# A change to a kernel

A Trainium2 kernel in raw Bass. Each change is traced through the code before it is run; then its result is given, and at the end why.

## The inputs

From the reference program:

~~~python
kernel_name = 'mk_cond_resid_d2_seqx_r8_403dd4'
~~~

The reference program's inputs, by name, type and shape:

~~~text
x: float32 [8, 128, 512]
itok_B_0_23: int32 [8]
itok_B_2_6: int32 [8]
L0_cond_W: float32 [512, 512]
L0_cond_b: float32 [512]
L0_cond_lora_As: float32 [32, 512, 16]
L0_cond_lora_Bs: float32 [32, 16, 512]
L1_cond_W_gate: float32 [1376, 512]
L1_cond_W_up: float32 [1376, 512]
L1_cond_W_down: float32 [512, 1376]
L1_cond_A_gate: float32 [1, 16, 16, 512]
L1_cond_B_gate: float32 [1, 16, 1376, 16]
L1_cond_A_up: float32 [1, 16, 16, 512]
L1_cond_B_up: float32 [1, 16, 1376, 16]
L1_cond_A_down: float32 [1, 16, 16, 1376]
L1_cond_B_down: float32 [1, 16, 512, 16]
~~~

## The kernel

This version passes the check below.

~~~python
from contextlib import ExitStack
import concourse.bass as bass
from concourse import mybir
P = 128
F32 = mybir.dt.float32
F32R = mybir.dt.float32r
I32 = mybir.dt.int32
ALU = mybir.AluOpType
ACT = mybir.ActivationFunctionType
SEQS, SEQ_LEN, H, F, RANK = 8, 128, 512, 1376, 16
SLOTS0, SLOTS1 = 32, 16
TOKENS = SEQS * SEQ_LEN
HALF = TOKENS // 2
PAIRS = SEQS // 2
PAIR = 2 * SEQ_LEN
KT = H // P
FT = -(-F // P)
F_LAST = F - (FT - 1) * P
BLOCK = 4
BLOCKS = (FT - 1) // BLOCK
TAIL = FT - BLOCKS * BLOCK
BW = 2 * P
STAGE_A = KT // 2
STAGE_F = STAGE_A + 1
STAGE_BF = KT // 2
STAGE_BD = STAGE_BF + FT
C_MASK0, C_MASK1, C_SB, C_LB, C_ST, C_LT = 0, PAIR, 2 * PAIR, 2 * PAIR + 1, 2 * PAIR + 2, 2 * PAIR + 3
C_COLS = 2 * PAIR + 4
CREDIT = 2
WARM_UP = 10
def build(nc, xT, indices, w0T, bias, a0, b0, wgT, wuT, agu, bgu, wdT, ad, ad_last, bd, consts, outT):
    with ExitStack() as ctx:
        def sb(name, shape, dt=F32):
            return ctx.enter_context(nc.sbuf_tensor(name, shape, dt))
        def bank(name):
            return ctx.enter_context(nc.psum_tensor(name, [P, HALF], F32))
        def sem(name):
            return ctx.enter_context(nc.semaphore(name))
        bgu_rows = nc.dram_tensor("bgu_rows", (SEQS * RANK, 2 * F), F32, kind="Internal").ap()
        bd_rows = nc.dram_tensor("bd_rows", (SEQS * RANK, H), F32, kind="Internal").ap()
        idx = sb("idx", [1, 2 * SEQS], I32)
        cst = sb("cst", [P, C_COLS])
        bias_sb = sb("bias_sb", [P, KT])
        x = sb("x", [P, KT, TOKENS])
        x1_hi = sb("x1_hi", [P, KT, TOKENS], F32R)
        x1_lo_sb = sb("x1_lo", [P, KT, TOKENS], F32R)
        act_hi = sb("act_hi", [P, BLOCK, TOKENS], F32R)
        act_lo = sb("act_lo", [P, BLOCK, TOKENS], F32R)
        raw_w = sb("raw_w", [P, 2, 2, KT, P])
        w_hi = sb("w_hi", [P, 2, 2, KT, P], F32R)
        w_lo = sb("w_lo", [P, 2, 2, KT, P], F32R)
        raw_agu = sb("raw_agu", [P, SEQS, 2, KT, RANK])
        raw_b = sb("raw_b", [P, 2, PAIRS, 2, P])
        b_x = sb("b_x", [P, 2, PAIRS, 2, P], F32R)
        raw_d = sb("raw_d", [P, 2, BLOCK, P])
        wd_hi = sb("wd_hi", [P, 2, BLOCK, P], F32R)
        wd_lo = sb("wd_lo", [P, 2, BLOCK, P], F32R)
        raw_a = sb("raw_a", [P, SEQS, BLOCK, RANK])
        a_x = sb("a_x", [P, BLOCK, 2, 2, 4 * RANK], F32R)
        t_low = sb("t_low", [2 * 32, 2, PAIR])
        t_sum = sb("t_sum", [2 * 32, 2, PAIR])
        t_whole = sb("t_whole", [P, 2, PAIR])
        t_hi = sb("t_hi", [P, 2, PAIR], F32R)
        zeros = sb("zeros", [P, HALF], F32R)
        t_x = sb("t_x", [P, PAIRS, PAIR], F32R)
        tgu_x = sb("tgu_x", [P, PAIRS, 2, PAIR], F32R)
        sil = sb("sil", [P, 2, HALF])
        act = sb("act", [P, 2, HALF])
        t_bank = [bank("t_bank0"), bank("t_bank1")]
        d_bank = [bank("d_bank0"), bank("d_bank1")]
        gu_bank = [[bank(f"gu_bank{h}{o}") for o in range(2)] for h in range(2)]
        wide = [gu_bank[0][0], gu_bank[0][1], gu_bank[1][0], gu_bank[1][1]]
        l0_bank = wide + [d_bank[0], d_bank[1], t_bank[0], t_bank[1]]
        tail_bank = [d_bank[0], d_bank[1]] + wide + [d_bank[0], d_bank[1]]
        idx_in, cst_in = sem("idx_in"), sem("cst_in")
        bias_in, b0_in = sem("bias_in"), sem("b0_in")
        x_in = [sem(f"x_in{k}") for k in range(KT)]
        x_in_late = sem("x_in_late")
        w_in = [[sem(f"w_in{s}{o}") for o in range(2)] for s in range(2)]
        agu_in, a0_in, ad_in = sem("agu_in"), sem("a0_in"), sem("ad_in")
        b0_gathered, bgu_gathered, bd_gathered = sem("b0_gathered"), sem("bgu_gathered"), sem("bd_gathered")
        b_in = [sem("b_in0"), sem("b_in1")]
        d_in = [sem("d_in0"), sem("d_in1")]
        w_hi_ok, w_ok, w_free = sem("w_hi_ok"), sem("w_ok"), sem("w_free")
        w0_hi_ok, w0_ok = sem("w0_hi_ok"), sem("w0_ok")
        agu_hi_ok, agu_ok = sem("agu_hi_ok"), sem("agu_ok")
        f_hi_ok, f_ok = sem("f_hi_ok"), sem("f_ok")
        b_hi_ok, b_ok = sem("b_hi_ok"), sem("b_ok")
        d_hi_ok, d_ok, d_free = sem("d_hi_ok"), sem("d_ok"), sem("d_free")
        a_hi_ok, a_ok, a_free = sem("a_hi_ok"), sem("a_ok"), sem("a_free")
        x_hi_ok, x_lo_dve, x_lo_pool = sem("x_hi_ok"), sem("x_lo_dve"), sem("x_lo_pool")
        t_psum_ok, t_low_ok, t_sum_ok, t_whole_ok = (
            sem("t_psum_ok"), sem("t_low_ok"), sem("t_sum_ok"), sem("t_whole_ok"))
        t_round_ok, t_hi_ok, t_lo_ok = sem("t_round_ok"), sem("t_hi_ok"), sem("t_lo_ok")
        l0_ok, x1_ok, x1_hi_ok = sem("l0_ok"), sem("x1_ok"), sem("x1_hi_ok")
        x1_lo_dve, x1_lo_pool = sem("x1_lo_dve"), sem("x1_lo_pool")
        gate_ok, up_ok, silu_ok, act_ok = sem("gate_ok"), sem("up_ok"), sem("silu_ok"), sem("act_ok")
        act_hi_ok, act_lo_ok = sem("act_hi_ok"), sem("act_lo_ok")
        down_ok, added = sem("down_ok"), sem("added")
        zeros_ok, out_done = sem("zeros_ok"), sem("out_done")
        def cols(h):
            return slice(h * HALF, (h + 1) * HALF)
        def last_parts(ht, h):
            if (ht, h) == (KT - 1, 1):
                return [slice(HALF, HALF + PAIR), slice(HALF + PAIR, TOKENS)]
            return [cols(h)]
        def f32(ap):
            return ap.bitcast(F32)
        def w_in_count(s):
            return 16 * (s // 2 + 1 - (1 if s % 2 == STAGE_A % 2 else 0)) if s > STAGE_A else 16
        def f_in_count(b, j):
            return b * (16 * BLOCK // 2) + w_in_count(STAGE_F + j)
        def b_in_count(b, j):
            return b * (64 * BLOCK // 2) + 64 * (j // 2 + 1)
        def t_places(out, rows, q0):
            return [(out[32 * q:32 * q + 32], rows) for q in (q0, q0 + 1)]
        def t_pairs(h, q0):
            return [place for a in range(2)
                    for place in t_places(t_x[:, 2 * h + a, :], slice(32 * a, 32 * a + 32), q0)]
        def tgu_pairs(h, q0):
            return [place for a in range(2) for o in range(2)
                    for place in t_places(tgu_x[:, 2 * h + a, o, :],
                                          slice(64 * a + 32 * o, 64 * a + 32 * o + 32), q0)]
        def w_slot(j):
            return (STAGE_F + j) % 2
        def b_slot(j):
            return (STAGE_BF + j) % 2
        def agu_views(w, s):
            half, a, e = s // 4, s % 4 // 2, s % 2
            to = w[:, STAGE_A % 2, half, :, 64 * a:64 * a + 64].rearrange("p k (o e r) -> p k o e r", o=2, e=2)
            return to[:, :, :, e, :], raw_agu[:, s].rearrange("p o k r -> p k o r")
        def slots(engine, first, count):
            _, values = nc.values_load_multi_w_load_instructions(
                idx[0:1, first:first + SEQS], engines=(engine,), min_val=0, max_val=count - 1)
            return values
        def a_part(h, part):
            return a_x[:, :, h, part, :].rearrange("p k (s r) -> p k s r", s=SEQS // 2)
        def a_whole(h):
            return raw_a[:, h * SEQS // 2:(h + 1) * SEQS // 2].rearrange("p s k r -> p k s r")
        block = ctx.enter_context(nc.Block())
        @block.sync
        def _(sp):
            def load_x(k):
                sp.dma_start(x[:, k, cols(0)], xT[0, :, k]).then_inc(x_in[k], 16)
            def load_w0(s, outs=(0, 1)):
                for o in outs:
                    sp.dma_start(raw_w[:, s, o, :, :], w0T[2 * s + o]).then_inc(w_in[s][o], 16)
            def load_b(slot, rows, c0, width, done):
                for q in range(4):
                    src = rows[:, bass.ds(c0, width)].rearrange("(a p) f -> p a f", a=PAIRS)
                    dst = raw_b[32 * q:32 * q + 32, slot, :, :, :].rearrange("p a o f -> p a (o f)")
                    sp.dma_start(dst[:, :, 0:width], src).then_inc(done, 16)
            load_w0(0, (0,))
            for k in range(1, KT):
                load_x(k)
            load_w0(0, (1,))
            load_w0(1)
            sp.dma_start(x[:, :, cols(1)], xT[1]).then_inc(x_in_late, 16)
            sp.wait_ge(idx_in, 16)
            slot0 = slots(mybir.EngineType.SP, 0, SLOTS0)
            for s in range(SEQS):
                sp.dma_start(raw_a[:, s, :, :],
                             a0[bass.ds(slot0[s], 1)].rearrange("a p k r -> (a p) k r")).then_inc(a0_in, 16)
            for s in range(SEQS):
                rows = slice(s % 2 * RANK, (s % 2 + 1) * RANK)
                sp.dma_start(raw_b[rows, :, s // 2, :, :],
                             b0[bass.ds(slot0[s], 1)].rearrange("a r (i o f) -> (a r) i o f", i=2, o=2)
                             ).then_inc(b0_gathered, 16)
            sp.dma_start(cst[:, :], consts).then_inc(cst_in, 16)
            slot1 = slots(mybir.EngineType.SP, SEQS, SLOTS1)
            sp.wait_ge(b0_gathered, 16 * SEQS)
            for q in range(1, 4):
                sp.dma_start(raw_b[32 * q:32 * q + 32], raw_b[0:32]).then_inc(b0_in, 16)
            sp.dma_start(bias_sb[:, :], bias).then_inc(bias_in, 16)
            for s in range(SEQS):
                sp.dma_start(bgu_rows[s * RANK:(s + 1) * RANK, :],
                             bgu[bass.ds(slot1[s], 1)].rearrange("a r f -> (a r) f")).then_inc(bgu_gathered, 16)
            def load_f_w(b, j, width=P):
                t = b * BLOCK + j
                if j >= 2:
                    sp.wait_ge(f_ok, t - 1)
                else:
                    sp.wait_ge(w_ok, STAGE_A - j)
                for o, w in ((0, wgT), (1, wuT)):
                    src = w[:, bass.ds(t * P, width)].rearrange("(k p) f -> p k f", p=P)
                    sp.dma_start(raw_w[:, w_slot(j), o, :, 0:width], src).then_inc(w_in[w_slot(j)][o], 16)
            def load_f_b(b, j):
                t = b * BLOCK + j
                sp.wait_ge(b_ok, t + (STAGE_BF - 1))
                load_b(b_slot(j), bgu_rows, t * BW, BW, b_in[b_slot(j)])
            def load_last_f_b(t):
                slot = b_slot(t)
                sp.wait_ge(b_ok, t + (STAGE_BF - 1))
                for q in range(4):
                    for o in range(2):
                        src = bgu_rows[:, t * BW + o * F_LAST:t * BW + (o + 1) * F_LAST]
                        sp.dma_start(raw_b[32 * q:32 * q + 32, slot, :, o, 0:F_LAST],
                                     src.rearrange("(a p) f -> p a f", a=PAIRS)).then_inc(b_in[slot], 16)
            def load_down_a(b, tiles):
                tail = isinstance(b, int)
                whole = tiles - 1 if tail else tiles
                sp.wait_ge(a_ok, b + 1)
                for s in range(SEQS):
                    src = ad[bass.ds(slot1[s], 1), :, bass.ds(b * BLOCK, whole), :]
                    sp.dma_start(raw_a[:, s, 0:whole, :], src.rearrange("a p k r -> (a p) k r")).then_inc(ad_in, 16)
                    if tail:
                        src = ad_last[bass.ds(slot1[s], 1)].rearrange("a p r -> (a p) r")
                        sp.dma_start(raw_a[0:F_LAST, s, whole, :], src).then_inc(ad_in, 16)
            def load_down_w(b, ht, tiles):
                whole = tiles - 1 if isinstance(b, int) else tiles
                sp.wait_ge(d_ok, b * KT + (ht + 1))
                src = wdT[bass.ds(b * (BLOCK * P), whole * P), ht * P:(ht + 1) * P]
                sp.dma_start(raw_d[:, ht % 2, 0:whole, :],
                             src.rearrange("(k p) f -> p k f", p=P)).then_inc(d_in[ht % 2], 16)
                if whole < tiles:
                    sp.dma_start(raw_d[0:F_LAST, ht % 2, whole, :],
                                 wdT[F - F_LAST:F, ht * P:(ht + 1) * P]).then_inc(d_in[ht % 2], 16)
            load_f_w(0, 0)
            sp.wait_ge(bgu_gathered, 16 * SEQS)
            load_f_b(0, 0)
            load_f_w(0, 1)
            load_f_b(0, 1)
            for s in range(SEQS):
                sp.dma_start(bd_rows[s * RANK:(s + 1) * RANK, :],
                             bd[bass.ds(slot1[s], 1)].rearrange("a r f -> (a r) f")).then_inc(bd_gathered, 16)
            with sp.Fori(0, BLOCKS) as b:
                load_f_w(b, 2)
                load_f_b(b, 2)
                load_f_w(b, 3)
                load_f_b(b, 3)
                load_down_a(b, BLOCK)
                load_down_w(b, 0, BLOCK)
                load_down_w(b, 1, BLOCK)
                load_f_w(b, 4)
                load_f_b(b, 4)
                load_down_w(b, 2, BLOCK)
                load_down_w(b, 3, BLOCK)
                load_f_w(b, 5)
                load_f_b(b, 5)
            load_f_w(BLOCKS, 2, F_LAST)
            load_last_f_b(FT - 1)
            load_down_a(BLOCKS, TAIL)
            for ht in range(2):
                load_down_w(BLOCKS, ht, TAIL)
            sp.wait_ge(bd_gathered, 16 * SEQS)
            for o in range(KT // 2):
                sp.wait_ge(b_ok, STAGE_BD + o - 1)
                load_b((STAGE_BD + o) % 2, bd_rows, o * BW, BW, b_in[(STAGE_BD + o) % 2])
                load_down_w(BLOCKS, 2 + o, TAIL)
            for ht in range(KT):
                for h in range(2):
                    parts = last_parts(ht, h)
                    for i, part in enumerate(parts):
                        sp.wait_ge(added, CREDIT + BLOCKS * 2 * KT + 2 * ht + h + i + 1)
                        sp.dma_start(outT[ht, :, part], x[:, ht, part]).then_inc(out_done, 16)
            sp.wait_ge(out_done, 16 * (2 * KT + 1))
        @block.scalar
        def _(eng):
            eng.sem_inc(silu_ok, CREDIT)
            eng.dma_start(x[:, 0, cols(0)], xT[0, :, 0]).then_inc(x_in[0], 16)
            eng.wait_ge(zeros_ok, 1)
            eng.activation(act[0:1, 0, 0:2], f32(zeros[0:1, 0:2]), ACT.Silu)
            def round_to(out, in_, scale=1.0):
                return eng.activation(out, in_, ACT.Copy, scale=scale)
            def x_hi(h, k):
                eng.wait_ge(x_in_late if h else x_in[k], 16)
                round_to(act_hi[:, k, cols(h)], x[:, k, cols(h)]).then_inc(x_hi_ok, 1)
            def b_hi_part(slot):
                round_to(b_x[:, slot], raw_b[:, slot], cst[:, C_SB:C_SB + 1]).then_inc(b_hi_ok, 1)
            def a_hi_part():
                for h in range(2):
                    last = round_to(a_part(h, 0), a_whole(h))
                last.then_inc(a_hi_ok, 1)
            def t_low_part(n, h):
                eng.wait_ge(t_psum_ok, n)
                for a in range(2):
                    last = round_to(t_low[32 * a:32 * a + 32, h, :],
                                    t_bank[h][64 + 32 * a:96 + 32 * a, a * PAIR:(a + 1) * PAIR])
                last.then_inc(t_low_ok, 1)
            def t_hi_part(n, h, places, rows):
                eng.wait_ge(t_whole_ok, n)
                round_to(t_hi[0:rows, h, :], t_whole[0:rows, h, :]).then_inc(t_round_ok, 1)
                for out, src in places(h, 0):
                    last = round_to(out, t_whole[src, h, :])
                last.then_inc(t_hi_ok, 1)
            def x1_hi_part(h, ot):
                eng.wait_ge(x1_ok, h * KT + ot + 1)
                round_to(x1_hi[:, ot, cols(h)], x[:, ot, cols(h)]).then_inc(x1_hi_ok, 1)
            eng.wait_ge(w_in[0][0], 16)
            round_to(w_hi[:, 0, 0], raw_w[:, 0, 0]).then_inc(w0_hi_ok, 1)
            for k in range(KT):
                x_hi(0, k)
            eng.wait_ge(w_in[0][1], 16)
            round_to(w_hi[:, 0, 1], raw_w[:, 0, 1]).then_inc(w_hi_ok, 1)
            eng.wait_ge(w_in[1][0], 16)
            eng.wait_ge(w_in[1][1], 16)
            round_to(w_hi[:, 1], raw_w[:, 1]).then_inc(w_hi_ok, 1)
            for k in range(KT):
                x_hi(1, k)
            eng.wait_ge(a0_in, 16 * SEQS)
            a_hi_part()
            for h in range(2):
                t_low_part(h + 1, h)
            for h in range(2):
                t_hi_part(h + 1, h, t_pairs, 64)
            eng.wait_ge(cst_in, 16)
            eng.wait_ge(b0_in, 16 * 3)
            for s in range(2):
                b_hi_part(s)
            eng.wait_ge(agu_in, 16 * SEQS)
            eng.wait_ge(w_free, 1)
            for s in range(SEQS):
                dst, src = agu_views(w_hi, s)
                last = round_to(dst, src)
            last.then_inc(agu_hi_ok, 1)
            def w_f_hi(b, j):
                for o in range(2):
                    eng.wait_ge(w_in[w_slot(j)][o], f_in_count(b, j))
                if j == 1:
                    eng.wait_ge(t_psum_ok, 4)
                else:
                    eng.wait_ge(w_free, b * BLOCK + (STAGE_A + max(j - 1, 0)))
                round_to(w_hi[:, w_slot(j)], raw_w[:, w_slot(j)]).then_inc(f_hi_ok, 1)
            def b_f_hi(b, j, more=0):
                eng.wait_ge(b_in[b_slot(j)], b_in_count(b, j) + more)
                if j >= 2:
                    eng.wait_ge(up_ok, b * (2 * BLOCK) + 2 * j)
                b_hi_part(b_slot(j))
            def f_hi(b, j, more=0):
                w_f_hi(b, j)
                b_f_hi(b, j, more)
            def a_d_hi(b, landed):
                eng.wait_ge(ad_in, landed)
                eng.wait_ge(a_free, b + 1)
                a_hi_part()
            def d_hi_part(b, ht, landed):
                eng.wait_ge(d_in[ht % 2], landed)
                if ht >= 2 and isinstance(b, int):
                    eng.wait_ge(d_free, ht - 1)
                elif ht >= 2:
                    eng.wait_ge(down_ok, b * (2 * KT) + (2 * ht - 2))
                round_to(wd_hi[:, ht % 2], raw_d[:, ht % 2]).then_inc(d_hi_ok, 1)
            def gate_tile(b, j, rows):
                for h in range(2):
                    n = 2 * (b * BLOCK + j) + h
                    eng.wait_ge(gate_ok, n + 1)
                    eng.wait_ge(act_ok, n + 1)
                    eng.activation(sil[0:rows, h], gu_bank[h][0][0:rows], ACT.Silu).then_inc(silu_ok, 1)
                    eng.wait_ge(act_ok, CREDIT + n + 1)
                    round_to(act_hi[0:rows, j, cols(h)], act[0:rows, h]).then_inc(act_hi_ok, 1)
            for ot in range(KT):
                x1_hi_part(0, ot)
            w_f_hi(0, 0)
            for ot in range(KT):
                x1_hi_part(1, ot)
            b_f_hi(0, 0)
            for h in range(2):
                t_hi_part(3 + h, h, tgu_pairs, P)
                if h == 0:
                    f_hi(0, 1)
            with eng.Fori(0, BLOCKS) as b:
                gate_tile(b, 0, P)
                f_hi(b, 2)
                gate_tile(b, 1, P)
                f_hi(b, 3)
                a_d_hi(b, 16 * SEQS * (b + 1))
                gate_tile(b, 2, P)
                f_hi(b, 4)
                for ht in range(2):
                    d_hi_part(b, ht, 32 * b + 16)
                gate_tile(b, 3, P)
                f_hi(b, 5)
                for ht in range(2, KT):
                    d_hi_part(b, ht, 32 * b + 32)
            extra = [64 if (STAGE_BD + o) % 2 == b_slot(TAIL - 1) else 0 for o in range(2)]
            gate_tile(BLOCKS, 0, P)
            f_hi(BLOCKS, 2, 64)
            a_d_hi(BLOCKS, 16 * SEQS * (BLOCKS + 2))
            d_hi_part(BLOCKS, 0, 32 * BLOCKS + 32)
            gate_tile(BLOCKS, 1, P)
            d_hi_part(BLOCKS, 1, 32 * BLOCKS + 32)
            b_f_hi(BLOCKS, TAIL, extra[0])
            gate_tile(BLOCKS, 2, F_LAST)
            b_f_hi(BLOCKS, TAIL + 1, extra[1])
            for h in range(2):
                t_low_part(5 + h, h)
                if h == 1:
                    d_hi_part(BLOCKS, 2, 32 * BLOCKS + 64)
                t_hi_part(5 + h, h, t_pairs, 64)
            d_hi_part(BLOCKS, 3, 32 * BLOCKS + 64)
        @block.vector
        def _(eng):
            eng.sem_inc(act_ok, CREDIT)
            eng.sem_inc(d_ok, CREDIT)
            eng.sem_inc(added, CREDIT)
            def minus(out, whole, hi):
                return eng.tensor_tensor(out, whole, f32(hi), ALU.subtract)
            def x_lo_part(h, k):
                eng.wait_ge(x_hi_ok, h * KT + k + 1)
                minus(act_lo[:, k, cols(h)], x[:, k, cols(h)], act_hi[:, k, cols(h)]).then_inc(x_lo_dve, 1)
            def b_lo_part(n, slot):
                eng.wait_ge(b_hi_ok, n)
                eng.scalar_tensor_tensor(out=b_x[:, slot].rearrange("p a o f -> p (a o f)"),
                                         in0=raw_b[:, slot].rearrange("p a o f -> p (a o f)"),
                                         scalar=cst[:, C_LB:C_LB + 1],
                                         in1=f32(b_x[:, slot].rearrange("p a o f -> p (a o f)")),
                                         op0=ALU.mult, op1=ALU.add).then_inc(b_ok, 1)
            def a_lo_part(n):
                eng.wait_ge(a_hi_ok, n)
                for h in range(2):
                    last = minus(a_part(h, 1), a_whole(h), a_part(h, 0))
                last.then_inc(a_ok, 1)
            def t_summed(n, h, mask, sums):
                eng.wait_ge(t_low_ok, sums // 2)
                for a in range(2):
                    row, col = slice(32 * a, 32 * a + 32), slice(a * PAIR, (a + 1) * PAIR)
                    eng.tensor_tensor(t_sum[row, h, :], t_bank[h][row, col], t_low[row, h, :],
                                      ALU.add).then_inc(t_sum_ok, 1)
                eng.wait_ge(t_sum_ok, sums)
                eng.tensor_tensor(t_whole[0:64, h, :], t_sum[:, h, :], cst[0:64, mask:mask + PAIR],
                                  ALU.mult).then_inc(t_whole_ok, 1)
            def t_gate_up(n, h):
                eng.wait_ge(t_psum_ok, n)
                for a in range(2):
                    row, col = slice(64 * a, 64 * a + 64), slice(a * PAIR, (a + 1) * PAIR)
                    last = eng.tensor_tensor(t_whole[row, h, :], d_bank[h][row, col],
                                             cst[row, C_MASK1:C_MASK1 + PAIR], ALU.mult)
                last.then_inc(t_whole_ok, 1)
            def t_lo_part(n, h, places):
                eng.wait_ge(t_round_ok, n)
                for out, src in places(h, 2):
                    last = minus(out, t_whole[src, h, :], t_hi[src, h, :])
                last.then_inc(t_lo_ok, 1)
            def x1_part(h, ot):
                eng.wait_ge(l0_ok, h * KT + ot + 1)
                eng.scalar_tensor_tensor(out=x[:, ot, cols(h)], in0=l0_bank[h * KT + ot][:, :],
                                         scalar=bias_sb[:, ot:ot + 1], in1=x[:, ot, cols(h)],
                                         op0=ALU.add, op1=ALU.add).then_inc(x1_ok, 1)
            eng.wait_ge(w0_hi_ok, 1)
            minus(w_lo[:, 0, 0], raw_w[:, 0, 0], w_hi[:, 0, 0]).then_inc(w0_ok, 1)
            for k in range(KT):
                x_lo_part(0, k)
            eng.wait_ge(w_hi_ok, 1)
            minus(w_lo[:, 0, 1], raw_w[:, 0, 1], w_hi[:, 0, 1]).then_inc(w_ok, 1)
            eng.wait_ge(w_hi_ok, 2)
            minus(w_lo[:, 1], raw_w[:, 1], w_hi[:, 1]).then_inc(w_ok, 1)
            x_lo_part(1, 1)
            x_lo_part(1, 3)
            a_lo_part(1)
            eng.wait_ge(cst_in, 16)
            for h in range(2):
                t_summed(h + 1, h, C_MASK0, 2 * h + 2)
            for h in range(2):
                t_lo_part(h + 1, h, t_pairs)
            b_lo_part(1, 0)
            b_lo_part(2, 1)
            def x1_lo(h, ot):
                eng.wait_ge(x1_hi_ok, h * KT + ot + 1)
                minus(x1_lo_sb[:, ot, cols(h)], x[:, ot, cols(h)], x1_hi[:, ot, cols(h)]).then_inc(x1_lo_dve, 1)
            eng.wait_ge(bias_in, 16)
            for h in range(2):
                x1_part(h, 0)
                if h == 1:
                    x1_lo(0, 3)
                x1_part(h, 1)
                x1_part(h, 2)
                x1_lo(h, 1)
                x1_part(h, 3)
                x1_lo(h, 2)
            x1_lo(1, 3)
            def b_f_lo(b, j):
                b_lo_part(b * BLOCK + (STAGE_BF + j + 1), b_slot(j))
            def d_lo_part(b, ht):
                eng.wait_ge(d_hi_ok, b * KT + (ht + 1))
                minus(wd_lo[:, ht % 2], raw_d[:, ht % 2], wd_hi[:, ht % 2]).then_inc(d_ok, 1)
            def up_tile(b, j, rows):
                for h in range(2):
                    n = 2 * (b * BLOCK + j) + h
                    eng.wait_ge(up_ok, CREDIT + n + 1)
                    eng.wait_ge(silu_ok, CREDIT + n + 1)
                    eng.wait_ge(act_lo_ok, n + 1)
                    eng.tensor_tensor(act[0:rows, h], gu_bank[h][1][0:rows], sil[0:rows, h],
                                      ALU.mult).then_inc(act_ok, 1)
            def add_down(b, ht, banks):
                for h in range(2):
                    eng.wait_ge(down_ok, b * (2 * KT) + (2 * ht + h + 1))
                    eng.tensor_tensor(x[:, ht, cols(h)], banks[h][:, :], x[:, ht, cols(h)],
                                      ALU.add).then_inc(added, 1)
            b_f_lo(0, 0)
            for h in range(2):
                t_gate_up(3 + h, h)
                t_lo_part(3 + h, h, tgu_pairs)
            b_f_lo(0, 1)
            with eng.Fori(0, BLOCKS) as b:
                up_tile(b, 0, P)
                b_f_lo(b, 2)
                up_tile(b, 1, P)
                b_f_lo(b, 3)
                a_lo_part(b + 2)
                up_tile(b, 2, P)
                b_f_lo(b, 4)
                d_lo_part(b, 0)
                d_lo_part(b, 1)
                up_tile(b, 3, P)
                b_f_lo(b, 5)
                for ht in range(KT):
                    add_down(b, ht, d_bank)
                    if ht + 2 < KT:
                        d_lo_part(b, ht + 2)
            up_tile(BLOCKS, 0, P)
            b_f_lo(BLOCKS, 2)
            a_lo_part(BLOCKS + 2)
            d_lo_part(BLOCKS, 0)
            up_tile(BLOCKS, 1, P)
            d_lo_part(BLOCKS, 1)
            b_f_lo(BLOCKS, TAIL)
            up_tile(BLOCKS, 2, F_LAST)
            for h in range(2):
                t_summed(5 + h, h, C_MASK1, 2 * h + 6)
                t_lo_part(5 + h, h, t_pairs)
            b_f_lo(BLOCKS, TAIL + 1)
            for n in range(2 * KT):
                ht, h = n // 2, n % 2
                eng.wait_ge(down_ok, BLOCKS * (2 * KT) + n + 1)
                for part in last_parts(ht, h):
                    in_bank = slice(part.start - h * HALF, part.stop - h * HALF)
                    eng.tensor_tensor(x[:, ht, part], tail_bank[n][:, in_bank], x[:, ht, part],
                                      ALU.add).then_inc(added, 1)
        @block.gpsimd
        def _(eng):
            eng.sem_inc(act_lo_ok, CREDIT)
            eng.memset(f32(zeros[:, :]), 0.0).then_inc(zeros_ok, 1)
            def minus(out, whole, hi):
                return eng.tensor_tensor(out, whole, f32(hi), ALU.subtract)
            eng.dma_start(idx[:, :], indices).then_inc(idx_in, 16)
            eng.wait_ge(idx_in, 16)
            slot1 = slots(mybir.EngineType.Pool, SEQS, SLOTS1)
            for s in range(SEQS):
                eng.dma_start(raw_agu[:, s, :, :, :], agu[bass.ds(slot1[s], 1)].rearrange(
                    "a p o k r -> (a p) o k r")).then_inc(agu_in, 16)
            for k in (0, 2):
                eng.wait_ge(x_hi_ok, KT + k + 1)
                minus(act_lo[:, k, cols(1)], x[:, k, cols(1)], act_hi[:, k, cols(1)]).then_inc(x_lo_pool, 1)
            eng.wait_ge(agu_hi_ok, 1)
            for s in range(SEQS):
                hi, src = agu_views(w_hi, s)
                dst, _ = agu_views(w_lo, s)
                last = minus(dst, src, hi)
            last.then_inc(agu_ok, 1)
            for h in range(2):
                eng.wait_ge(x1_hi_ok, h * KT + 1)
                minus(x1_lo_sb[:, 0, cols(h)], x[:, 0, cols(h)], x1_hi[:, 0, cols(h)]).then_inc(x1_lo_pool, 1)
            def f_lo(b, j):
                eng.wait_ge(f_hi_ok, b * BLOCK + (j + 1))
                minus(w_lo[:, w_slot(j)], raw_w[:, w_slot(j)], w_hi[:, w_slot(j)]).then_inc(f_ok, 1)
            def act_lo_tile(b, j, rows):
                for h in range(2):
                    eng.wait_ge(act_hi_ok, 2 * (b * BLOCK + j) + h + 1)
                    minus(act_lo[0:rows, j, cols(h)], act[0:rows, h],
                          act_hi[0:rows, j, cols(h)]).then_inc(act_lo_ok, 1)
            f_lo(0, 0)
            f_lo(0, 1)
            with eng.Fori(0, BLOCKS) as b:
                for j in range(BLOCK):
                    act_lo_tile(b, j, P)
                    f_lo(b, j + 2)
            act_lo_tile(BLOCKS, 0, P)
            f_lo(BLOCKS, 2)
            act_lo_tile(BLOCKS, 1, P)
            act_lo_tile(BLOCKS, 2, F_LAST)
            for ht in range(2, KT):
                eng.wait_ge(d_hi_ok, BLOCKS * KT + ht + 1)
                minus(wd_lo[:, ht % 2], raw_d[:, ht % 2], wd_hi[:, ht % 2]).then_inc(d_ok, 1)
        @block.tensor
        def _(eng):
            eng.sem_inc(up_ok, CREDIT)
            def split_product(out, hi, lo, in_hi, in_lo, start, stop=False):
                eng.matmul(out, hi, in_hi, start=start, stop=False)
                eng.matmul(out, hi, in_lo, start=False, stop=False)
                return eng.matmul(out, lo, in_hi, start=False, stop=stop)
            def wide_sum(out, slot, o, in_hi, in_lo, h, ks=range(KT)):
                for k in ks:
                    last = split_product(out, w_hi[:, slot, o, k, :], w_lo[:, slot, o, k, :],
                                         in_hi[:, k, cols(h)], in_lo[:, k, cols(h)], k == 0)
                return last
            def lora(out, slot, o, t, h):
                for a in range(2):
                    last = eng.matmul(out[:, a * PAIR:(a + 1) * PAIR], b_x[:, slot, 2 * h + a, o, :],
                                      t[:, 2 * h + a, :], start=False, stop=a == 1)
                return last
            def l0_main(h, ot):
                return wide_sum(l0_bank[h * KT + ot][:, :], ot // 2, ot % 2, act_hi, act_lo, h)
            def project(out, h, n_k, start, first, k_rows=P, stop=True):
                for k in range(n_k):
                    if first is not None:
                        eng.wait_ge(act_lo_ok, first + 2 * k)
                    rows = slice(0, k_rows if k == n_k - 1 else P)
                    for v in (act_hi, act_lo):
                        last = eng.matmul(out, a_x[rows, k, h, :, :].rearrange("p v c -> p (v c)"),
                                          v[rows, k, cols(h)], start=start and k == 0 and v is act_hi,
                                          stop=stop and k == n_k - 1 and v is act_lo)
                return last
            def t_ready(n):
                eng.wait_ge(t_hi_ok, n)
                eng.wait_ge(t_lo_ok, n)
            def l0_lora(h, ot):
                return lora(l0_bank[h * KT + ot], ot // 2, ot % 2, t_x, h).then_inc(l0_ok, 1)
            eng.wait_ge(zeros_ok, 1)
            for _ in range(WARM_UP):
                eng.matmul(d_bank[0][:, :], zeros[:, 0:P], zeros[:, :], start=True, stop=True)
            eng.wait_ge(w0_ok, 1)
            for k in range(KT):
                eng.wait_ge(x_lo_dve, k + 1)
                split_product(l0_bank[0][:, :], w_hi[:, 0, 0, k, :], w_lo[:, 0, 0, k, :],
                              act_hi[:, k, cols(0)], act_lo[:, k, cols(0)], k == 0)
            eng.wait_ge(w_ok, 1)
            l0_main(0, 1)
            eng.wait_ge(w_ok, 2)
            l0_main(0, 2)
            l0_main(0, 3)
            eng.wait_ge(a_ok, 1)
            project(t_bank[0][:, :], 0, KT, True, None).then_inc(t_psum_ok, 1)
            eng.wait_ge(x_lo_pool, 2)
            eng.wait_ge(x_lo_dve, KT + 2)
            project(t_bank[1][:, :], 1, KT, True, None).then_inc(t_psum_ok, 1)
            eng.sem_inc(a_free, 1)
            l0_main(1, 0)
            l0_main(1, 1).then_inc(w_free, 1)
            t_ready(1)
            wide_sum(l0_bank[KT + 2][:, :], 1, 0, act_hi, act_lo, 1, ks=(0, 1))
            for s in range(2):
                eng.wait_ge(b_ok, s + 1)
                for ot in (2 * s, 2 * s + 1):
                    l0_lora(0, ot)
                wide_sum(l0_bank[KT + 2][:, :], 1, 0, act_hi, act_lo, 1, ks=(2 + s,))
            t_ready(2)
            for ot in range(KT - 1):
                l0_lora(1, ot)
            l0_main(1, 3).then_inc(w_free, 1)
            l0_lora(1, KT - 1)
            for h in range(2):
                eng.wait_ge(x1_ok, KT + h + 1)
                if h == 0:
                    eng.wait_ge(agu_ok, 1)
                for k in range(KT):
                    if k == 0:
                        eng.wait_ge(x1_lo_pool, h + 1)
                    else:
                        eng.wait_ge(x1_lo_dve, h * (KT - 1) + k)
                    last = split_product(d_bank[h][:, :], w_hi[:, STAGE_A % 2, h, k, :],
                                         w_lo[:, STAGE_A % 2, h, k, :], x1_hi[:, k, cols(h)],
                                         x1_lo_sb[:, k, cols(h)], k == 0, k == KT - 1)
                last.then_inc(t_psum_ok, 1)
            for h in range(2):
                eng.matmul(t_bank[h][:, :], zeros[:, 0:P], zeros[:, :], start=True, stop=False)
            def f_tile(b, j, last_tile=False):
                width = F_LAST if last_tile else P
                t = b * BLOCK + j
                ws, bs = w_slot(j), b_slot(j)
                eng.wait_ge(f_ok, t + 1)
                for h in range(2):
                    n = 2 * t + h
                    for o in range(2):
                        eng.wait_ge((silu_ok, act_ok)[o], n + 1)
                        for k in range(KT):
                            last = split_product(gu_bank[h][o][0:width, :], w_hi[:, ws, o, k, 0:width],
                                                 w_lo[:, ws, o, k, 0:width], x1_hi[:, k, cols(h)],
                                                 x1_lo_sb[:, k, cols(h)], k == 0)
                    if h == 1:
                        last.then_inc(w_free, 1)
                    else:
                        eng.wait_ge(b_ok, t + (STAGE_BF + 1))
                    t_ready(3 + h)
                    for o in range(2):
                        for a in range(2):
                            last = eng.matmul(gu_bank[h][o][0:width, a * PAIR:(a + 1) * PAIR],
                                              b_x[:, bs, 2 * h + a, o, 0:width], tgu_x[:, 2 * h + a, o, :],
                                              start=False, stop=a == 1)
                        last.then_inc((gate_ok, up_ok)[o], 1)
            def down_sum(out, ht, h, n_k, k_rows=P, stop=True):
                for k in range(n_k):
                    rows = slice(0, k_rows if k == n_k - 1 else P)
                    last = split_product(out, wd_hi[rows, ht % 2, k, :], wd_lo[rows, ht % 2, k, :],
                                         act_hi[rows, k, cols(h)], act_lo[rows, k, cols(h)], k == 0,
                                         stop and k == n_k - 1)
                return last
            with eng.Fori(0, BLOCKS) as b:
                for j in range(BLOCK):
                    f_tile(b, j)
                eng.wait_ge(a_ok, b + 2)
                for n in range(2 * KT):
                    ht, h = n // 2, n % 2
                    if ht == 0:
                        last = project(t_bank[h][:, :], h, BLOCK, False, b * (2 * BLOCK) + (CREDIT + h + 1),
                                       stop=False)
                        if h == 1:
                            last.then_inc(a_free, 1)
                    if h == 0:
                        eng.wait_ge(d_ok, b * KT + (CREDIT + ht + 1))
                    eng.wait_ge(added, b * (2 * KT) + (n + 1))
                    down_sum(d_bank[h][:, :], ht, h, BLOCK).then_inc(down_ok, 1)
            for j in range(TAIL):
                f_tile(BLOCKS, j, j == TAIL - 1)
            eng.wait_ge(a_ok, BLOCKS + 2)
            def down_main(n):
                ht, h = n // 2, n % 2
                eng.wait_ge(d_ok, BLOCKS * KT + CREDIT + ht + 1)
                if n < 2:
                    project(t_bank[h][:, :], h, TAIL, False, BLOCKS * 2 * BLOCK + CREDIT + h + 1,
                            F_LAST).then_inc(t_psum_ok, 1)
                    eng.wait_ge(added, BLOCKS * 2 * KT + n + 1)
                elif n >= 6:
                    eng.wait_ge(added, BLOCKS * 2 * KT + CREDIT + n - 5)
                last = down_sum(tail_bank[n][:, :], ht, h, TAIL, F_LAST, stop=False)
                if h == 1:
                    last.then_inc(d_free, 1)
            def down_lora(n):
                ht, h = n // 2, n % 2
                if n < 2:
                    t_ready(5 + n)
                eng.wait_ge(b_ok, STAGE_BD + ht // 2 + 1)
                lora(tail_bank[n], (STAGE_BD + ht // 2) % 2, ht % 2, t_x, h).then_inc(down_ok, 1)
            for n, loras in enumerate([(), (), (0,), (1, 2), (3,), (4, 5), (6,), (7,)]):
                down_main(n)
                for m in loras:
                    down_lora(m)
def kernel(x, itok_B_0_23, itok_B_2_6, L0_cond_W, L0_cond_b, L0_cond_lora_As, L0_cond_lora_Bs, L1_cond_W_gate,
           L1_cond_W_up, L1_cond_W_down, L1_cond_A_gate, L1_cond_B_gate, L1_cond_A_up, L1_cond_B_up,
           L1_cond_A_down, L1_cond_B_down):
    import numpy as np
    import concourse.bacc as bacc
    from concourse.bass_utils import run_bass_kernel_spmd
    def tiles(a):
        return a.reshape(a.shape[0], -1, P, a.shape[-1]).transpose(0, 2, 1, 3)
    p, t = np.arange(P), np.arange(PAIR)
    same = (p[:, None] % 32 // RANK == t[None, :] // SEQ_LEN).astype(np.float32)
    b_low, t_low = (p // 32 % 2).astype(np.float32), (p // 64).astype(np.float32)
    consts = np.concatenate([same * 2.0, same * 0.5, np.stack([1 - 2 * b_low, b_low, 1 - 2 * t_low, t_low], 1)],
                            axis=1).astype(np.float32)
    whole = (FT - 1) * P
    b_gate, b_up = (a[0].transpose(0, 2, 1) for a in (L1_cond_B_gate, L1_cond_B_up))
    b_gu = np.stack([b_gate[:, :, :whole].reshape(SLOTS1, RANK, FT - 1, P),
                     b_up[:, :, :whole].reshape(SLOTS1, RANK, FT - 1, P)], axis=3)
    b_last = np.stack([b_gate[:, :, whole:], b_up[:, :, whole:]], axis=2)
    arrays = {
        "xT": x.reshape(2, HALF, KT, P).transpose(0, 3, 2, 1),
        "indices": np.concatenate([itok_B_0_23, itok_B_2_6]).reshape(1, 2 * SEQS),
        "w0T": L0_cond_W.reshape(KT, P, KT, P).transpose(0, 3, 2, 1),
        "bias": L0_cond_b.reshape(KT, P).T,
        "a0": tiles(L0_cond_lora_As),
        "b0": L0_cond_lora_Bs,
        "wgT": L1_cond_W_gate.T,
        "wuT": L1_cond_W_up.T,
        "agu": np.stack([tiles(a[0].transpose(0, 2, 1)) for a in (L1_cond_A_gate, L1_cond_A_up)], axis=2),
        "bgu": np.concatenate([b_gu.reshape(SLOTS1, RANK, -1),
                               b_last.reshape(SLOTS1, RANK, -1)], axis=2),
        "wdT": L1_cond_W_down.T,
        "ad": tiles(L1_cond_A_down[0].transpose(0, 2, 1)[:, :whole]),
        "ad_last": L1_cond_A_down[0].transpose(0, 2, 1)[:, whole:],
        "bd": L1_cond_B_down[0].transpose(0, 2, 1),
        "consts": consts,
    }
    arrays = {name: np.ascontiguousarray(a) for name, a in arrays.items()}
    nc = bacc.Bacc("TRN2", target_bir_lowering=False, num_devices=1)
    ins = {name: nc.dram_tensor(name, a.shape, mybir.dt.from_np(a.dtype), kind="ExternalInput").ap()
           for name, a in arrays.items()}
    outT = nc.dram_tensor("outT", (KT, P, TOKENS), F32, kind="ExternalOutput").ap()
    build(nc, outT=outT, **ins)
    result = run_bass_kernel_spmd(nc, [arrays], core_ids=[0])
    return result.results[0]["outT"].reshape(H, TOKENS).T.reshape(SEQS, SEQ_LEN, H)
~~~

## The check

Each version is built for the chip and then run in the instruction-level simulator with its race detector on. The run must end, and the outputs must be finite and agree with the reference within bounds. A version can fail by a data race, a semaphore race, a deadlock, NaN or inf, wrong values, a read of memory that it has not written, or a refusal by the build. The simulator fills memory that was never written with NaN and refuses most reads of bytes that still belong to an earlier tile.

## Change 1, to the kernel above

~~~diff
--- before.py
+++ after.py
@@ -24,10 +24,9 @@
 STAGE_F = STAGE_A + 1
 STAGE_BF = KT // 2
 STAGE_BD = STAGE_BF + FT
-C_MASK0, C_MASK1, C_SB, C_LB, C_ST, C_LT = 0, PAIR, 2 * PAIR, 2 * PAIR + 1, 2 * PAIR + 2, 2 * PAIR + 3
-C_COLS = 2 * PAIR + 4
+C_MASK0, C_MASK1, C_SB, C_LB, C_COLS = 0, PAIR, 2 * PAIR, 2 * PAIR + 1, 2 * PAIR + 2
 CREDIT = 2
-WARM_UP = 10
+WARM_UP = 8
 def build(nc, xT, indices, w0T, bias, a0, b0, wgT, wuT, agu, bgu, wdT, ad, ad_last, bd, consts, outT):
     with ExitStack() as ctx:
         def sb(name, shape, dt=F32):
@@ -100,16 +99,15 @@
         zeros_ok, out_done = sem("zeros_ok"), sem("out_done")
         def cols(h):
             return slice(h * HALF, (h + 1) * HALF)
-        def last_parts(ht, h):
-            if (ht, h) == (KT - 1, 1):
-                return [slice(HALF, HALF + PAIR), slice(HALF + PAIR, TOKENS)]
-            return [cols(h)]
+        out_parts = [(n // 2, n % 2, slice(0, HALF)) for n in range(2 * KT - 1)]
+        out_parts += [(KT - 1, 1, slice(a * PAIR, (a + 1) * PAIR)) for a in range(2)]
+        def of_half(h, part):
+            return slice(h * HALF + part.start, h * HALF + part.stop)
         def f32(ap):
             return ap.bitcast(F32)
-        def w_in_count(s):
-            return 16 * (s // 2 + 1 - (1 if s % 2 == STAGE_A % 2 else 0)) if s > STAGE_A else 16
         def f_in_count(b, j):
-            return b * (16 * BLOCK // 2) + w_in_count(STAGE_F + j)
+            s = STAGE_F + j
+            return b * (16 * BLOCK // 2) + 16 * (s // 2 + 1 - (s % 2 == STAGE_A % 2))
         def b_in_count(b, j):
             return b * (64 * BLOCK // 2) + 64 * (j // 2 + 1)
         def t_places(out, rows, q0):
@@ -247,13 +245,10 @@
                 sp.wait_ge(b_ok, STAGE_BD + o - 1)
                 load_b((STAGE_BD + o) % 2, bd_rows, o * BW, BW, b_in[(STAGE_BD + o) % 2])
                 load_down_w(BLOCKS, 2 + o, TAIL)
-            for ht in range(KT):
-                for h in range(2):
-                    parts = last_parts(ht, h)
-                    for i, part in enumerate(parts):
-                        sp.wait_ge(added, CREDIT + BLOCKS * 2 * KT + 2 * ht + h + i + 1)
-                        sp.dma_start(outT[ht, :, part], x[:, ht, part]).then_inc(out_done, 16)
-            sp.wait_ge(out_done, 16 * (2 * KT + 1))
+            for i, (ht, h, part) in enumerate(out_parts):
+                sp.wait_ge(added, CREDIT + BLOCKS * 2 * KT + i + 1)
+                sp.dma_start(outT[ht, :, of_half(h, part)], x[:, ht, of_half(h, part)]).then_inc(out_done, 16)
+            sp.wait_ge(out_done, 16 * len(out_parts))
         @block.scalar
         def _(eng):
             eng.sem_inc(silu_ok, CREDIT)
@@ -410,7 +405,7 @@
                 for h in range(2):
                     last = minus(a_part(h, 1), a_whole(h), a_part(h, 0))
                 last.then_inc(a_ok, 1)
-            def t_summed(n, h, mask, sums):
+            def t_summed(h, mask, sums):
                 eng.wait_ge(t_low_ok, sums // 2)
                 for a in range(2):
                     row, col = slice(32 * a, 32 * a + 32), slice(a * PAIR, (a + 1) * PAIR)
@@ -449,7 +444,7 @@
             a_lo_part(1)
             eng.wait_ge(cst_in, 16)
             for h in range(2):
-                t_summed(h + 1, h, C_MASK0, 2 * h + 2)
+                t_summed(h, C_MASK0, 2 * h + 2)
             for h in range(2):
                 t_lo_part(h + 1, h, t_pairs)
             b_lo_part(1, 0)
@@ -516,16 +511,13 @@
             b_f_lo(BLOCKS, TAIL)
             up_tile(BLOCKS, 2, F_LAST)
             for h in range(2):
-                t_summed(5 + h, h, C_MASK1, 2 * h + 6)
+                t_summed(h, C_MASK1, 2 * h + 6)
                 t_lo_part(5 + h, h, t_pairs)
             b_f_lo(BLOCKS, TAIL + 1)
-            for n in range(2 * KT):
-                ht, h = n // 2, n % 2
-                eng.wait_ge(down_ok, BLOCKS * (2 * KT) + n + 1)
-                for part in last_parts(ht, h):
-                    in_bank = slice(part.start - h * HALF, part.stop - h * HALF)
-                    eng.tensor_tensor(x[:, ht, part], tail_bank[n][:, in_bank], x[:, ht, part],
-                                      ALU.add).then_inc(added, 1)
+            for i, (ht, h, part) in enumerate(out_parts):
+                eng.wait_ge(down_ok, BLOCKS * (2 * KT) + i + 1)
+                eng.tensor_tensor(x[:, ht, of_half(h, part)], tail_bank[2 * ht + h][:, part],
+                                  x[:, ht, of_half(h, part)], ALU.add).then_inc(added, 1)
         @block.gpsimd
         def _(eng):
             eng.sem_inc(act_lo_ok, CREDIT)
@@ -608,11 +600,16 @@
             eng.wait_ge(zeros_ok, 1)
             for _ in range(WARM_UP):
                 eng.matmul(d_bank[0][:, :], zeros[:, 0:P], zeros[:, :], start=True, stop=True)
-            eng.wait_ge(w0_ok, 1)
+            eng.wait_ge(w0_hi_ok, 1)
             for k in range(KT):
+                w, v, out = w_hi[:, 0, 0, k, :], act_hi[:, k, cols(0)], l0_bank[0][:, :]
+                eng.wait_ge(x_hi_ok, k + 1)
+                eng.matmul(out, w, v, start=k == 0, stop=False)
+                if k == 0:
+                    eng.wait_ge(w0_ok, 1)
+                eng.matmul(out, w_lo[:, 0, 0, k, :], v, start=False, stop=False)
                 eng.wait_ge(x_lo_dve, k + 1)
-                split_product(l0_bank[0][:, :], w_hi[:, 0, 0, k, :], w_lo[:, 0, 0, k, :],
-                              act_hi[:, k, cols(0)], act_lo[:, k, cols(0)], k == 0)
+                eng.matmul(out, w, act_lo[:, k, cols(0)], start=False, stop=False)
             eng.wait_ge(w_ok, 1)
             l0_main(0, 1)
             eng.wait_ge(w_ok, 2)
@@ -677,12 +674,12 @@
                                               b_x[:, bs, 2 * h + a, o, 0:width], tgu_x[:, 2 * h + a, o, :],
                                               start=False, stop=a == 1)
                         last.then_inc((gate_ok, up_ok)[o], 1)
-            def down_sum(out, ht, h, n_k, k_rows=P, stop=True):
+            def down_sum(out, ht, h, n_k, k_rows=P, stop=True, part=slice(0, HALF)):
                 for k in range(n_k):
                     rows = slice(0, k_rows if k == n_k - 1 else P)
-                    last = split_product(out, wd_hi[rows, ht % 2, k, :], wd_lo[rows, ht % 2, k, :],
-                                         act_hi[rows, k, cols(h)], act_lo[rows, k, cols(h)], k == 0,
-                                         stop and k == n_k - 1)
+                    last = split_product(out[:, part], wd_hi[rows, ht % 2, k, :], wd_lo[rows, ht % 2, k, :],
+                                         act_hi[rows, k, of_half(h, part)], act_lo[rows, k, of_half(h, part)],
+                                         k == 0, stop and k == n_k - 1)
                 return last
             with eng.Fori(0, BLOCKS) as b:
                 for j in range(BLOCK):
@@ -720,10 +717,15 @@
                     t_ready(5 + n)
                 eng.wait_ge(b_ok, STAGE_BD + ht // 2 + 1)
                 lora(tail_bank[n], (STAGE_BD + ht // 2) % 2, ht % 2, t_x, h).then_inc(down_ok, 1)
-            for n, loras in enumerate([(), (), (0,), (1, 2), (3,), (4, 5), (6,), (7,)]):
+            for n, loras in enumerate([(), (), (0,), (1, 2), (3,), (4, 5), (6,)]):
                 down_main(n)
                 for m in loras:
                     down_lora(m)
+            eng.wait_ge(added, BLOCKS * 2 * KT + CREDIT + 2)
+            for a, (ht, h, part) in enumerate(out_parts[-2:]):
+                down_sum(tail_bank[-1], ht, h, TAIL, F_LAST, stop=False, part=part)
+                eng.matmul(tail_bank[-1][:, part], b_x[:, (STAGE_BD + ht // 2) % 2, 2 * h + a, ht % 2, :],
+                           t_x[:, 2 * h + a, :], start=False, stop=True).then_inc(down_ok, 1)
 def kernel(x, itok_B_0_23, itok_B_2_6, L0_cond_W, L0_cond_b, L0_cond_lora_As, L0_cond_lora_Bs, L1_cond_W_gate,
            L1_cond_W_up, L1_cond_W_down, L1_cond_A_gate, L1_cond_B_gate, L1_cond_A_up, L1_cond_B_up,
            L1_cond_A_down, L1_cond_B_down):
@@ -734,8 +736,8 @@
         return a.reshape(a.shape[0], -1, P, a.shape[-1]).transpose(0, 2, 1, 3)
     p, t = np.arange(P), np.arange(PAIR)
     same = (p[:, None] % 32 // RANK == t[None, :] // SEQ_LEN).astype(np.float32)
-    b_low, t_low = (p // 32 % 2).astype(np.float32), (p // 64).astype(np.float32)
-    consts = np.concatenate([same * 2.0, same * 0.5, np.stack([1 - 2 * b_low, b_low, 1 - 2 * t_low, t_low], 1)],
+    b_low = (p // 32 % 2).astype(np.float32)
+    consts = np.concatenate([same * 2.0, same * 0.5, np.stack([1 - 2 * b_low, b_low], 1)],
                             axis=1).astype(np.float32)
     whole = (FT - 1) * P
     b_gate, b_up = (a[0].transpose(0, 2, 1) for a in (L1_cond_B_gate, L1_cond_B_up))
~~~

### Trace

1. Hunks in order.
   - Constants: `C_ST`, `C_LT` go, `C_COLS` is `2 * PAIR + 2`, `WARM_UP` 8. Touches `cst`.
   - Helpers: `out_parts` and `of_half` replace `last_parts`; `w_in_count` is folded into `f_in_count`.
   - SP: output loop over `out_parts`; `added`, `out_done`.
   - Vector: `t_summed` loses `n`; final adds wait `down_ok` once per part.
   - Tensor start: first L0 product opened out; `w0_hi_ok`, `x_hi_ok`, `w0_ok`, `x_lo_dve`, bank `gu_bank00`.
   - Tensor `down_sum` gains `part`.
   - Tensor tail: n = 7 leaves the list and becomes two half-width sums into `tail_bank[-1]`, each incrementing `down_ok`.
   - Host: `consts` loses two columns.

2. Constants. PAIR = 256, so `C_COLS` = 514. The host concatenates 256 + 256 + 2 = 514 columns. `C_SB` = 512 and `C_LB` = 513 match `np.stack([1 - 2 * b_low, b_low], 1)`. No printed line uses `C_ST` or `C_LT`, or the host `t_low`. The warm-up count changes only repeated zero products into `d_bank[0]`, later restarted with start=True. Closed.

3. `f_in_count`. STAGE_A = 2 and STAGE_F = 3, so s is at least 3 and the old early branch was never taken there. For j = 0, s = 3: 16 * (1 + 1 - 0) = 32, as before. For j = 1, s = 4: 16 * (2 + 1 - 1) = 32. For j = 5, s = 8: 16 * 4 = 64. The boolean subtracts as an integer. The counts are unchanged.

4. Output list. KT = 4, so n = 0..6 give seven full halves, then (3, 1, 0:256) and (3, 1, 256:512): nine entries. `of_half(1, 256:512)` is 768:1024. FT = 11, BLOCKS = 2, TAIL = 3, F_LAST = 96. SP waits `added` at 2 + 16 + i + 1: 19 first, 23 at i = 4, 27 last. Vector starts with CREDIT 2, adds 16 in the loop and 9 in the tail, reaching 27. `out_done` is 144 for nine DMAs. The counts close, and each DMA reads a part whose add has incremented.

5. `t_summed` used `n` nowhere in its printed body, and both calls drop that argument. Closed.

6. First product. Does the high product read `w_hi[:, 0, 0]` and `act_hi` before they are written? ScalarE writes the former with `.then_inc(w0_hi_ok, 1)`, awaited at 1. It writes `act_hi[:, k, cols(0)]` with `x_hi_ok`, awaited at k + 1: 1, 2, 3, 4. Those increments come from one engine in k order. `w_lo[:, 0, 0]` is awaited by `w0_ok` at 1 before the second matmul, and `act_lo` by `x_lo_dve` at k + 1 before the third. Start is true only at k = 0, on the first of the twelve matmuls into `l0_bank[0]` = `gu_bank00`. VectorE also waits on `w0_hi_ok`, but waiting does not consume it. Closed.

7. `down_sum`. With the default `part`, `of_half(h, slice(0, 512))` equals `cols(h)`, so old callers are unchanged. With a part, output `out[:, part]` and moving operand `act_hi[rows, k, of_half(1, part)]` are both 256 wide. The last k uses 96 rows in the weights and moving operands alike. Legal shapes within one bank.

8. Does dropping n = 7 from `down_main` lose a wait or increment?
   - `d_ok` for ht = 3 was already awaited by `down_main(6)`.
   - The old `added` wait was 16 + 2 + 7 - 5 = 20; the new `BLOCKS * 2 * KT + CREDIT + 2` is also 20, reached after the tail add for n = 1 has read `d_bank[1]`.
   - `b_ok` for ht // 2 = 1 was awaited in `down_lora(4)`, and `t_ready(6)` in `down_lora(1)`.
   - `d_free` now reaches 3, from n = 1, 3, 5; its only waits are ht - 1 = 1 and 2.
   No starvation results.

9. Does the second part's start destroy the first part? Under the Trainium skill's PSUM page, a `first_mm` matmul clears written bits for the whole bank in its quadrants, not data. Part 0 is finished when part 1 starts: its sums and its `lora` term are issued first, and matmuls complete in program order. Columns 0:256 therefore keep their data. The sums in columns 256:512 overwrite at k = 0 and accumulate afterwards. The values are right if the accesses do not collide.

10. Final adds and tail, with numbers. Loop `down_ok` ends at 16. `down_lora(0..6)` raises it to 23. The last matmul of part 0 raises it to 24. VectorE at i = 7 waits `BLOCKS * (2 * KT) + i + 1` = 24 and then executes a `tensor_tensor` with `tail_bank[2 * ht + h][:, part]` = `tail_bank[7][:, 0:256]`, which is `d_bank[1]`.
    Meanwhile TensorE goes straight from that incrementing matmul to a = 1. `down_sum(tail_bank[-1], ...)` issues nine matmuls into `d_bank[1][:, 256:512]`, then one `b_x` product there. The only `added` wait, 20, stands before the `for a` loop. Nothing inside it waits for `added` 26, the value set by the i = 7 add.

11. Does disjointness by columns save this? `d_bank1` is `[P, HALF]` F32: 512 * 4 = 2048 bytes per partition, exactly one bank, and both engines touch all 128 partitions, hence all four quadrants. The PSUM page says that a TensorE write and a VectorE read of one bank and quadrant at the same time raise a collision, also at disjoint columns, and that readers mostly get wrong data. It asks for guarding by bank and quadrant. The two accesses are unordered: TensorE has no wait after 24, and VectorE's wait is satisfied while the a = 1 matmuls are next in the queue. Before the change, `down_ok` 24 followed the whole of n = 7, so VectorE read the bank only after its last writer.

12. Could another semaphore keep TensorE back by accident? The a = 1 operands `wd_hi`, `wd_lo`, `act_hi`, `act_lo`, `b_x` and `t_x` were ready for a = 0, with no wait between. VectorE could be late with earlier adds: the 20 wait lets the adds for n = 2..6 remain outstanding. That could shift the overlap in time, but it is no ordering, and a late i = 7 read would be safe only by luck. VectorE's i = 8 read waits for 25, after all writes, and is safe.

13. Weighing. The counts balance, so no deadlock is seen; every new read has a writer ordered before it; values and shapes hold. The one fault is the unordered pair of step 10: VectorE reading `d_bank[1]` columns 0:256 against TensorE's a = 1 writes to columns 256:512 of that bank. It is a PSUM bank conflict between two engines, which a race detector that works by bank would meet at the tail. The remaining doubt is whether it tracks disjoint columns as separate. The forecast is a data race.

Verdict before the run: it fails with a data race (chance of passing: 14 in 100).

### Result

The version failed with a data race.

~~~text
PsumBankConflict: PSUM bank conflict (core 0): DVE READ(d_bank1) and the earlier PE WRITE(d_bank1) both use PSUM bank 3, partitions 0-31, and nothing orders them: the earlier instruction is PE instruction #1111 and engine DVE is only synchronized with PE instructions through #1101.
Prior Instruction I-2605 :  PE Matmult out=[dt.float32@d_bank1_set+256:[[512, 128], [1, 256]]] in=[dt.float32r@t_x_set+768:[[1024, 128], [1, 256]], dt.float32r@b_x_set+896:[[2048, 128], [1, 128]]] start_tensor_calc=False stop_tensor_calc=True tile_size=(128, 128) tile_position=(0, 0)  update:S[down_ok]++1
Current Instruction I-1375 : DVE TensorTensor wait:S[down_ok]>=24 out=[dt.float32@x_set+3584:[[4096, 128], [1, 256]]] in=[dt.float32@d_bank1_set:[[512, 128], [1, 256]], dt.float32@x_set+3584:[[4096, 128], [1, 256]]] op=AluOpType.add  update:S[added]++1
~~~

## Trying a fix

Step 10 names this fault: `Matmult` #1111, into `d_bank1_set+256`, is the a = 1 `b_x` product; DVE's `down_ok` >= 24 covers only #1101, the end of a = 0. The ten matmuls between need another bank; `t_bank[1]` is idle after `t_ready(6)`.

~~~diff
--- before.py
+++ after.py
@@ -71,5 +71,5 @@
         wide = [gu_bank[0][0], gu_bank[0][1], gu_bank[1][0], gu_bank[1][1]]
         l0_bank = wide + [d_bank[0], d_bank[1], t_bank[0], t_bank[1]]
-        tail_bank = [d_bank[0], d_bank[1]] + wide + [d_bank[0], d_bank[1]]
+        tail_bank = [d_bank[0], d_bank[1]] + wide + [d_bank[0], d_bank[1], t_bank[1]]
         idx_in, cst_in = sem("idx_in"), sem("cst_in")
         bias_in, b0_in = sem("bias_in"), sem("b0_in")
@@ -517,5 +517,5 @@
             for i, (ht, h, part) in enumerate(out_parts):
                 eng.wait_ge(down_ok, BLOCKS * (2 * KT) + i + 1)
-                eng.tensor_tensor(x[:, ht, of_half(h, part)], tail_bank[2 * ht + h][:, part],
+                eng.tensor_tensor(x[:, ht, of_half(h, part)], tail_bank[i][:, part],
                                   x[:, ht, of_half(h, part)], ALU.add).then_inc(added, 1)
         @block.gpsimd
@@ -724,6 +724,6 @@
             eng.wait_ge(added, BLOCKS * 2 * KT + CREDIT + 2)
             for a, (ht, h, part) in enumerate(out_parts[-2:]):
-                down_sum(tail_bank[-1], ht, h, TAIL, F_LAST, stop=False, part=part)
-                eng.matmul(tail_bank[-1][:, part], b_x[:, (STAGE_BD + ht // 2) % 2, 2 * h + a, ht % 2, :],
+                down_sum(tail_bank[2 * ht + h + a], ht, h, TAIL, F_LAST, stop=False, part=part)
+                eng.matmul(tail_bank[2 * ht + h + a][:, part], b_x[:, (STAGE_BD + ht // 2) % 2, 2 * h + a, ht % 2, :],
                            t_x[:, 2 * h + a, :], start=False, stop=True).then_inc(down_ok, 1)
 def kernel(x, itok_B_0_23, itok_B_2_6, L0_cond_W, L0_cond_b, L0_cond_lora_As, L0_cond_lora_Bs, L1_cond_W_gate,
~~~

Part 0 stays in `tail_bank[7]`, `d_bank[1]`; part 1 and its add use `tail_bank[8]`, `t_bank[1]`. The new risk is an earlier reader of `t_bank[1]`, but `t_ready(6)` in `down_lora(1)` follows both the ScalarE and VectorE reads there. Its first matmul starts a new group. No count or allocation changes, and DVE's 25 wait covers the second part. A hidden second fault seems unlikely. Chance of passing: 95 in 100.

The patched version passed the check.

The run confirms that moving part 1 to `t_bank[1]` leaves no unordered pair in one bank and that no other race shows, but the patched version was not run on a chip. The patch cures the fault and adds no wait: the read of part 0 may still overlap the matmuls of part 1. The wait for `added` 20 remains necessary for part 0, which reuses `d_bank[1]`.

## Why change 1 failed

The deciding rule is on the Trainium skill's PSUM page: two engines must be kept apart by bank and 32-partition quadrant, disjoint columns included. Before the change, one increment after the whole of n = 7 released both of its adds, so no write to that bank remained. On a chip (not run) an overlap would raise `PSUM_COLLISION`, and the read would mostly return wrong data.

The trace in hindsight. The forecast was right. Step 10 decided it, and step 11 supplied the bank rule. Recounted and holding: `added` reaches 2 + 16 + 9 = 27, `out_done` 144, `d_free` 3, and the i = 7 add sets 26. The doubt in step 13, whether disjoint columns are tracked as separate, is settled: the check objects by bank and partitions. Step 12 rightly gave no credit to timing. The run of the patched version showed no second fault.

To carry over. When one PSUM result is split into column parts so that evacuation of the first overlaps the matmuls of the next, check that the parts lie in different banks or quadrants, and that the new bank's previous reader is awaited.
